# A change to a kernel

A Trainium2 kernel in raw Bass. Each change is traced through the code before it is run; then its result is given, and at the end why.

## The inputs

From the reference program:

~~~python
kernel_name = 'mk_xattn_seq_d2_seqx_r8_7bf2e2'
~~~

The reference program's inputs, by name, type and shape:

~~~text
x: float32 [4, 512, 160]
ctx_768: float32 [4, 77, 96]
L0_xattn_Wq: float32 [160, 160]
L0_xattn_Wk: float32 [96, 160]
L0_xattn_Wv: float32 [96, 160]
L0_xattn_Wq_ca: float32 [4, 160]
L0_xattn_Wk_ca: float32 [96, 160]
L0_xattn_Wv_ca: float32 [96, 160]
L0_xattn_Wout: float32 [160, 160]
L0_xattn_b_out: float32 [160]
L1_xattn_g1: float32 [160]
L1_xattn_be1: float32 [160]
L1_xattn_wq1: float32 [160, 1280]
L1_xattn_wk1: float32 [160, 1280]
L1_xattn_wv1: float32 [160, 1280]
L1_xattn_wo1: float32 [1280, 160]
L1_xattn_bo1: float32 [160]
L1_xattn_g2: float32 [160]
L1_xattn_be2: float32 [160]
L1_xattn_wq2: float32 [160, 1280]
L1_xattn_wk2: float32 [96, 1280]
L1_xattn_wv2: float32 [96, 1280]
L1_xattn_wo2: float32 [1280, 160]
L1_xattn_bo2: float32 [160]
L1_xattn_g3: float32 [160]
L1_xattn_be3: float32 [160]
L1_xattn_w_ff1: float32 [160, 1280]
L1_xattn_b_ff1: float32 [1280]
L1_xattn_w_ff2: float32 [640, 160]
L1_xattn_b_ff2: float32 [160]
~~~

## The kernel

This version passes the check below. Parts that the changes do not touch are left out, as marked.

~~~python
from contextlib import ExitStack
import numpy as np
import concourse.bass as bass
from concourse import mybir
F32 = mybir.dt.float32
F32R = mybir.dt.float32r
ALU = mybir.AluOpType
ACT = mybir.ActivationFunctionType
AX_X = mybir.AxisListType.X
B, S, D = 4, 512, 160
P = 128
QT = S // P
DT = D - P
SK, CTX = 77, 96
NCA = 4
SE = SK - NCA
H0, HD0, HP = 8, 20, 32
G = H0 * HP // P
HG = H0 // G
H1, HD = 20, 64
INNER = H1 * HD
NPAIR = H1 // 2
# ... lines 23 to 26 left out
SCALE1 = float(HD) ** -0.5
class Signal:
    def __init__(self, ctx, nc, name, per, credit=0, step=1):
        self.sem = ctx.enter_context(nc.semaphore(name))
        self.per, self.credit, self.step = per, credit, step
    def at(self, b, k):
        return (b * self.per + (k + 1) + self.credit) * self.step
def over_batches(eng, body):
    with eng.Fori(0, B - 1) as b:
        body(b, True)
    body(B - 1, False)
# ... lines 38 to 41 left out
        sb = lambda n, s, d=F32: ctx.enter_context(nc.sbuf_tensor(name + n, s, d))
        self.hat = sb("hat", [P, QT, D])
        self.full = sb("full", [P, S])
        self.full_tail = sb("full_tail", [DT, S])
# ... lines 46 to 49 left out
        self.half = sb("half", [P, QT])
        self.eps = sb("eps", [P, QT])
        self.rstd = sb("rstd", [P, QT])
        sig = lambda n, per, credit=0: Signal(ctx, nc, name + n, per, credit)
# ... lines 54 to 59 left out
        self.s_hat = sig("hat_made", QT)
        self.s_turned = sig("turned", 2, 2)
        self.s_full = sig("full_made", 2, 2)
        self.s_hi = sig("hi_made", 3, 3)
        self.s_lo = sig("lo_made", 2, 2)
class Norm:
    def __init__(self, store, i, gain, shift):
        self.before, self.gain, self.shift = i * B, gain, shift
        self.x, self.hat, self.full, self.full_tail = store.x, store.hat, store.full, store.full_tail
        self.hi, self.lo, self.tail, self.stats = store.hi, store.lo, store.tail, store.stats
        self.moments, self.veps, self.half, self.eps = store.moments, store.veps, store.half, store.eps
        self.rstd, self.s_stats, self.s_noted, self.s_moments = store.rstd, store.s_stats, store.s_noted, store.s_moments
        self.s_half, self.s_veps, self.s_rstd, self.s_hat = store.s_half, store.s_veps, store.s_rstd, store.s_hat
        self.s_turned, self.s_full, self.s_hi, self.s_lo = store.s_turned, store.s_full, store.s_hi, store.s_lo
# ... lines 74 to 77 left out
    def start_tensor(self, pe):
        pe.sem_inc(self.s_turned.sem, 2)
    def start_scalar(self, act):
        act.sem_inc(self.s_full.sem, 2)
        act.sem_inc(self.s_hi.sem, 3)
    def start_vector(self, dve):
        dve.sem_inc(self.s_lo.sem, 2)
    def statistics(self, dve, b):
        for q in range(QT):
            dve.bn_stats(self.stats[:, q, :], self.x[:, bass.ds(b * QT + q, 1), :].rearrange("p a d -> p (a d)")).then_inc(self.s_stats.sem, 1)
        dve.wait_ge(self.s_stats.sem, self.s_stats.at(self.before + b, QT - 1))
        dve.sem_inc(self.s_noted, 1)
        for q in range(QT):
            dve.bn_aggr(self.moments[:, q, :], self.stats[:, q, :]).then_inc(self.s_moments.sem, 1)
    def deviations(self, pool, b):
        pool.wait_ge(self.s_moments.sem, self.s_moments.at(self.before + b, QT - 1))
        pool.tensor_tensor(self.veps[:], self.moments[:, :, 1], self.eps[:], ALU.add).then_inc(self.s_veps.sem, 1)
        pool.wait_ge(self.s_veps.sem, self.s_veps.at(self.before + b, 0))
        pool.tensor_tensor(self.rstd[:], self.veps[:], self.half[:], ALU.pow).then_inc(self.s_rstd.sem, 1)
    def standardize(self, dve, b):
        dve.wait_ge(self.s_rstd.sem, self.s_rstd.at(self.before + b, 0))
        dve.wait_ge(self.s_turned.sem, self.s_turned.at(self.before + b, -1))
# ... lines 100 to 122 stand in the diff
        act.copy(self.hi[:], self.full[:]).then_inc(self.s_hi.sem, 1)
        act.wait_ge(self.s_full.sem, self.s_full.at(self.before + b, 1))
        act.copy(self.tail[0:DT, :], self.full_tail[:]).then_inc(self.s_hi.sem, 1)
        act.copy(self.tail[2 * DT:3 * DT, :], self.full_tail[:]).then_inc(self.s_hi.sem, 1)
    def scale_and_round(self, act, b, banks, operands_free):
        self.scale(act, b, banks)
        self.round(act, b, operands_free)
    def remainder(self, dve, b, operands_free):
        operands_free(dve)
        dve.wait_ge(self.s_hi.sem, self.s_hi.at(self.before + b, 0))
        dve.tensor_tensor(self.lo[:], self.full[:], self.hi[:].bitcast(F32), ALU.subtract).then_inc(self.s_lo.sem, 1)
        dve.wait_ge(self.s_hi.sem, self.s_hi.at(self.before + b, 1))
        dve.tensor_tensor(self.tail[DT:2 * DT, :], self.full_tail[:], self.tail[0:DT, :].bitcast(F32), ALU.subtract).then_inc(self.s_lo.sem, 1)
    def ready(self, pe, b):
        pe.wait_ge(self.s_hi.sem, self.s_hi.at(self.before + b, 2))
        pe.wait_ge(self.s_lo.sem, self.s_lo.at(self.before + b, 1))
    def project(self, pe, bank, w, c0, n=P):
        c = slice(c0, c0 + n)
        pe.matmul(bank, w.hi[:, c], self.hi[:], start=True, stop=False)
        pe.matmul(bank, w.hi[:, c], self.lo[:], start=False, stop=False)
        pe.matmul(bank, w.lo[:, c], self.hi[:], start=False, stop=False)
        return pe.matmul(bank, w.tail[:, c], self.tail[:], start=False, stop=True)
    def project_tokens(self, pe, bank, w, c0, q, n=P):
        c, t = slice(c0, c0 + n), slice(q * P, (q + 1) * P)
        pe.matmul(bank, self.hi[:, t], w.hi[:, c], start=True, stop=False)
        pe.matmul(bank, self.lo[:, t], w.hi[:, c], start=False, stop=False)
        pe.matmul(bank, self.hi[:, t], w.lo[:, c], start=False, stop=False)
        return pe.matmul(bank, self.tail[:, t], w.tail[:, c], start=False, stop=True)
class Raw:
    def __init__(self, ctx, nc, name):
        self.main = ctx.enter_context(nc.sbuf_tensor(name + "main", [P, INNER], F32))
        self.tail = ctx.enter_context(nc.sbuf_tensor(name + "tail", [3 * DT, INNER], F32))
class Split:
    LOADS, ROUNDED, REST = 4, 2, 2
    def __init__(self, ctx, nc, name):
        sb = lambda n, s: ctx.enter_context(nc.sbuf_tensor(name + n, s, F32R))
        self.hi, self.lo, self.tail = sb("hi", [P, INNER]), sb("lo", [P, INNER]), sb("tail", [3 * DT, INNER])
    @staticmethod
    def load(sp, w, raw, loaded):
        sp.dma_start(raw.main[:], w[0:P, :]).then_inc(loaded, 16)
        for r in range(3):
            sp.dma_start(raw.tail[r * DT:(r + 1) * DT, :], w[P:D, :]).then_inc(loaded, 16)
    def round(self, act, raw, c, rounded):
        act.copy(self.hi[:, c], raw.main[:, c]).then_inc(rounded, 1)
        act.copy(self.tail[:, c], raw.tail[:, c]).then_inc(rounded, 1)
    def rest(self, dve, raw, c, made):
        low = slice(2 * DT, 3 * DT)
# ... lines 170 to 209 stand in the diff
        s_qhi = sig("q_rounded", NPAIR)
        s_khi = sig("k_rounded", NPAIR)
# ... lines 212 to 372 stand in the diff
            for s in (s_vsb, s_exp, s_att, s_evac_act):
                act.sem_inc(s.sem, s.credit)
            def operands_free(b):
# ... lines 376 to 439 stand in the diff
            over_batches(act, batch)
        @block.vector
        def _(dve):
            for s in (s_qlo, s_klo, s_evac, s_x):
                dve.sem_inc(s.sem, s.credit)
            def operands_free(b):
                def wait(eng):
                    eng.wait_ge(s_v.sem, s_v.at(b, -1))
                return wait
# ... lines 449 to 512 stand in the diff
                    w_q.rest(dve, raw, every, s_rest)
                update(b)
# ... lines 515 to 545 stand in the diff
    w = lambda n: t["L0_xattn_" + n]
    with ExitStack() as ctx:
        sb = lambda n, s, d=F32: ctx.enter_context(nc.sbuf_tensor("ad_" + n, s, d))
        sig = lambda n, per, credit=0, step=1: Signal(ctx, nc, "ad_" + n, per, credit, step)
        N1 = 4
        HC = H0 * HP
        wq = sb("wq", [P, G, H0, HP])
        wo = sb("wo", [P, G, D])
        wk, wv, wk_ca, wv_ca = (sb(n, [CTX, H0, HP]) for n in ("wk", "wv", "wk_ca", "wv_ca"))
        wq_ca = sb("wq_ca", [NCA, H0, HP])
        b_o = sb("b_out", [P, D])
        expand = sb("expand", [CTX, S])
        own = sb("own", [H0 * NCA, HC])
        context = sb("context", [SK, CTX])
        tokens = sb("tokens", [NCA, CTX])
        x_pad = sb("x_pad", [P, QT, H0, HP])
        x_t = sb("x_t", [P, G, S])
        c_t = sb("c_t", [CTX, SK])
        c_rep = sb("c_rep", [CTX, H0, NCA])
        q_t = sb("q_t", [P, G, S])
# ... lines 566 to 570 left out
        probs = sb("probs", [P, QT, G, HG, SE])
        turned = sb("turned", [SE, 2, S])
# ... lines 573 to 580 left out
        top, total, inverse = (sb(n, [P, QT, H0]) for n in ("top", "total", "inverse"))
# ... lines 582 to 612 left out
        s_q = sig("q_copied", G)
# ... lines 614 to 622 left out
        s_max = sig("max_made", QT)
        s_sub = sig("shifted", QT)
        s_exp = sig("exp_made", QT)
        s_sum = sig("sum_made", QT)
        s_inv = sig("inverse_made", QT)
        s_norm = sig("probs_scaled", QT)
# ... lines 629 to 635 left out
        s_turn = sig("turned_made", H0, 1)
        s_evac = [sig(f"turned_copied{i}", H0 // 2, 1) for i in range(2)]
        s_pv = sig("pv_made", H0, 2)
        s_add2 = sig("adapter_added", G, G)
        s_heads = sig("heads_copied", G)
        s_o = sig("out_projected", 2, 1)
        s_x = sig("x_updated", QT, QT)
# ... lines 643 to 645 left out
        def _(sp):
            rows = t["ctx_768"]
# ... lines 648 to 660 left out
            to = lambda h: slice(HP * (h % HG), HP * (h % HG) + HD0)
# ... lines 662 to 678 left out
        def _(pe):
# ... lines 680 to 683 left out
            def turn_inputs(b):
# ... lines 685 to 687 left out
                for g in range(G):
                    for q in range(QT):
                        last = pe.transpose(banks[2 + g][:, q * P:(q + 1) * P], x_pad[:, q, g * HG:(g + 1) * HG, :].rearrange("p h c -> p (h c)"), ident[:])
                    last.then_inc(s_xturn.sem, 1)
            def project_context(b):
# ... lines 693 to 696 left out
                for g in range(G):
                    cols = slice(g * HG, (g + 1) * HG)
                    pe.matmul(b_k[:, g * SE:(g + 1) * SE], flat(wk[:, cols, :]), c_t[:, 0:SE], start=True, stop=True)
                    last = pe.matmul(b_k[:, G * SE + g * NCA:G * SE + (g + 1) * NCA], flat(wk_ca[:, cols, :]), c_t[:, SE:SK], start=True, stop=True)
# ... lines 701 to 704 left out
            def project_queries(b):
                pe.wait_ge(s_wq, 16 * H0)
                pe.wait_ge(s_xt.sem, s_xt.at(b, G - 1))
                for g in range(G):
                    for k in range(G):
                        last = pe.matmul(banks[2 + g], flat(wq[:, k, g * HG:(g + 1) * HG, :]), x_t[:, k, :], start=(k == 0), stop=(k == G - 1))
# ... lines 711 to 714 left out
            def batch(b, more):
# ... lines 716 to 721 left out
                def scores(q):
# ... lines 723 to 728 left out
                    for g in range(G):
                        last = pe.matmul(banks[5 + g][:, 0:HG * SE], q_t[:, g, q * P:(q + 1) * P], k_diag[:, g, :, :].rearrange("p h k -> p (h k)"),
                                         start=True, stop=True)
                    last.then_inc(s_s.sem, 1)
                def turns1(h):
# ... lines 734 to 736 left out
                    for k in range(QT):
                        last = pe.transpose(banks[2 + h % 2][:, k * CTX:(k + 1) * CTX], probs1[:, h % N1, k * P:(k + 1) * P], ident[0:CTX, 0:CTX])
                    last.then_inc(s_turn1.sem, 1)
                def pv1(h):
                    g, j = divmod(h, HG)
                    pe.wait_ge(s_evac1.sem, s_evac1.at(b, h))
                    for k in range(QT):
                        last = pe.matmul(banks[7][j * HP:(j + 1) * HP, g * CTX:(g + 1) * CTX], x_pad[:, k, h, :], turned1[:, h % 2, k, :],
# ... lines 745 to 755 left out
                def turns(h):
# ... lines 757 to 761 left out
                    for q in range(QT):
                        last = pe.transpose(banks[2 + h % 2][0:SE, q * P:(q + 1) * P], probs[:, q, h // HG, h % HG, :], ident[:])
                    last.then_inc(s_turn.sem, 1)
                def pv(h):
                    g, j = divmod(h, HG)
                    pe.wait_ge(s_evac[h % 2].sem, s_evac[h % 2].at(b, h // 2))
                    pe.matmul(banks[g][j * HP:(j + 1) * HP, :], v[:, h * HP:(h + 1) * HP], turned[:, h % 2, :],
                              start=True, stop=False, skip_group_check=True).then_inc(s_pv.sem, 1)
                turns(0)
                pe.wait_ge(s_hs1.sem, s_hs1.at(b, 0))
                for g in range(G):
                    for k in range(G):
                        last = pe.matmul(banks[7][:, g * CTX:(g + 1) * CTX], flat(wq[:, k, g * HG:(g + 1) * HG, :]), hs1[:, k, :], start=(k == 0), stop=(k == G - 1))
# ... lines 775 to 936 left out
                def inverses(q):
                    dve.wait_ge(s_exp.sem, s_exp.at(b, q))
                    dve.tensor_reduce(total[:, q, :], heads_of(q), AX_X, ALU.add).then_inc(s_sum.sem, 1)
                    dve.wait_ge(s_sum.sem, s_sum.at(b, q))
                    dve.reciprocal(inverse[:, q, :], total[:, q, :]).then_inc(s_inv.sem, 1)
                def copy_turned(h):
                    dve.wait_ge(s_turn.sem, s_turn.at(b, h))
                    dve.wait_ge(s_pv.sem, s_pv.at(b, h - 2))
                    dve.tensor_copy(turned[:, h % 2, :], banks[2 + h % 2][0:SE, :]).then_inc(s_evac[1].sem, 1)
# ... lines 946 to 1019 left out
def crossattn(nc, x, ident, ln, next_ln, ctx_t, w_q, w_k, w_v, w_o, bias_o, banks, next_w, next_parts, raw, later):
    BUFS = 5
    LN_AT = 3
    SPLIT_AT = 7
    with ExitStack() as ctx:
        sb = lambda n, s, d=F32: ctx.enter_context(nc.sbuf_tensor("ca_" + n, s, d))
        sig = lambda n, per, credit=0, step=1: Signal(ctx, nc, "ca_" + n, per, credit, step)
# ... lines 1027 to 1030 left out
        probs = sb("probs", [P, BUFS, QT, 2, SK])
        turned = sb("turned", [SK, 2, S])
        att = sb("att", [P, NPAIR, S])
        top = sb("top", [P, BUFS, 2 * QT])
        total = sb("total", [P, BUFS, 2 * QT])
        inverse = sb("inverse", [P, BUFS, 2 * QT])
        b_proj, b_kv, b_turn, b_out = banks[0], banks[1], banks[2:4], banks[4:6]
        b_scores = banks.pair(6)
# ... lines 1039 to 1044 left out
        s_q = sig("q_projected", NPAIR, 2)
# ... lines 1046 to 1048 left out
        s_scores = sig("scores_made", NPAIR, BUFS)
        s_max = sig("max_made", NPAIR)
        s_sub = sig("shifted", NPAIR, 2)
        s_exp = sig("exp_made", NPAIR)
        s_sum = sig("sum_made", NPAIR)
        s_inv = sig("inverse_made", NPAIR)
        s_norm = sig("probs_scaled", NPAIR)
        s_turn = sig("turned_made", 2 * NPAIR, 2 * BUFS)
        s_evac = sig("turned_copied", 2 * NPAIR, 2)
        s_pv = sig("pv_made", 2 * NPAIR, 2 * BUFS)
        s_att = sig("att_copied", NPAIR, 2)
        s_o = sig("out_projected", 2, 2)
        s_bias = sig("bias_added", 1)
        s_x = sig("x_updated", QT, QT)
        s_raw, s_later = (ctx.enter_context(nc.semaphore(f"ca_{n}_loaded")) for n in ("raw", "later"))
# ... lines 1064 to 1066 left out
        def following(b, more):
            return (ln, b + 1, b + 1) if more else (next_ln, b + 1, 0)
# ... lines 1069 to 1084 left out
            def turn_norm(norm, b, nb):
                def bank_free(i):
                    if i == 0:
                        pe.wait_ge(s_qsb.sem, s_qsb.at(b, -1))
                    else:
                        pe.wait_ge(s_ksb.sem, s_ksb.at(b, -1))
                norm.turn(pe, nb, ident, b_ln, bank_free)
            def project(b, j):
                if j == 0:
                    ln.ready(pe, b)
                    pe.wait_ge(s_ctx.sem, s_ctx.at(b, 0))
                pe.wait_ge(s_qsb.sem, s_qsb.at(b, j - 1))
                ln.project(pe, b_proj, w_q, j * P).then_inc(s_q.sem, 1)
                pe.wait_ge(s_ksb.sem, s_ksb.at(b, 3 * j - 1))
                pe.matmul(b_kv[:, 0:SK], w_k[:, j * P:(j + 1) * P], ctx_b[:], start=True, stop=True)
                pe.matmul(b_kv[0:SK, P:2 * P], ctx_b[:], w_v[:, j * P:(j + 1) * P], start=True, stop=True).then_inc(s_kv.sem, 1)
            def scores(b, j):
                pe.wait_ge(s_qsb.sem, s_qsb.at(b, j))
                pe.wait_ge(s_ksb.sem, s_ksb.at(b, 3 * j + 2))
                pe.wait_ge(s_sub.sem, s_sub.at(b, j - 1))
                for q in range(QT):
                    last = pe.matmul(b_scores[:, q // 2, (q % 2) * 2 * SK:(q % 2 + 1) * 2 * SK], q_sb[:, j % BUFS, q * P:(q + 1) * P],
                                     k_diag[:, j % BUFS, :, :], start=True, stop=True)
                last.then_inc(s_scores.sem, 1)
            def turns(b, j):
                pe.wait_ge(s_norm.sem, s_norm.at(b, j))
                for e in range(2):
                    pe.wait_ge(s_evac.sem, s_evac.at(b, 2 * j + e - 2))
                    for q in range(QT):
                        last = pe.transpose(b_turn[e][0:SK, q * P:(q + 1) * P], probs[:, j % BUFS, q, e, :], ident[:])
                    last.then_inc(s_turn.sem, 1)
# ... lines 1116 to 1162 left out
            def exps(b, j):
                act.wait_ge(s_sub.sem, s_sub.at(b, j))
                p = probs[:, j % BUFS, :, :, :].rearrange("p a b c -> p (a b c)")
                act.activation(p, p, ACT.Exp).then_inc(s_exp.sem, 1)
            def copy_turned(b, j):
                for e in range(2):
                    act.wait_ge(s_turn.sem, s_turn.at(b, 2 * j + e))
                    act.wait_ge(s_pv.sem, s_pv.at(b, 2 * j + e - 2))
                    act.copy(turned[:, e, :], b_turn[e][0:SK, :]).then_inc(s_evac.sem, 1)
            def copy_att(b, j):
                act.wait_ge(s_pv.sem, s_pv.at(b, 2 * j + 1))
                act.wait_ge(s_o.sem, s_o.at(b, -1))
                act.copy(att[:, j, :], b_out[j % 2]).then_inc(s_att.sem, 1)
# ... lines 1176 to 1269 left out
            def scale(b, j):
                p = probs[:, j % BUFS, :, :, :].rearrange("p q e k -> p (q e) k")
                pool.wait_ge(s_inv.sem, s_inv.at(b, j))
                pool.tensor_tensor(p, p, inverse[:, j % BUFS, :].unsqueeze(2).broadcast_to([P, 2 * QT, SK]), ALU.mult).then_inc(s_norm.sem, 1)
# ... lines 1274 to 1289 left out
        sb = lambda n, s, d=F32: ctx.enter_context(nc.sbuf_tensor("ff_" + n, s, d))
        sig = lambda n, per, credit=0, step=1: Signal(ctx, nc, "ff_" + n, per, credit, step)
        gate = sb("gate", [P, 2, S])
        h = sb("h", [P, NF, S])
        b_gate, b_a, b_out, b_ln = banks[0:2], banks[2:4], banks[4:6], banks[6:8]
# ... lines 1295 to 1298 left out
        s_o = sig("out_projected", 2, 1)
        s_bias = sig("bias_added", 1)
        s_x = sig("x_updated", QT, QT)
# ... lines 1302 to 1308 left out
            def turn_norm(b):
                ln.turn(pe, b, ident, b_ln, lambda i: pe.wait_ge(ln.s_full.sem, ln.s_full.at(ln.before + b, i - 2)))
# ... lines 1311 to 1374 left out
            def batch(b, more):
                if more:
                    ln.deviations(pool, b + 1)
                pool.wait_ge(ln.s_hat.sem, ln.s_hat.at(ln.before + b, QT - 1))
                xt = x[:, bass.ds(b * QT, QT), :]
                pool.tensor_tensor(xt, xt, bias_o[:].unsqueeze(1).broadcast_to([P, QT, D]), ALU.add).then_inc(s_bias.sem, 1)
# ... lines 1381 to 1396 left out
    def pair(self, i):
        return self.psum[:, i:i + 2, :]
def build(nc, t, out):
    w = lambda n: t["L1_xattn_" + n]
    with ExitStack() as ctx:
        psum = ctx.enter_context(nc.psum_tensor("banks", [P, 8, 512], F32))
        banks = Banks(psum)
        keep = lambda n, s, d=F32: ctx.enter_context(nc.sbuf_tensor(n, s, d))
        x = keep("x", [P, B * QT, D])
        ident = keep("ident", [P, P])
        ctx_t = keep("ctx_t", [CTX, B, SK])
        bias = {n: keep(n, [P, D]) for n in ("bo1", "bo2")}
# ... lines 1409 to 1411 left out
        raw = Raw(ctx, nc, "raw_")
# ... lines 1413 to 1417 left out
        for name, to in gains.items():
# ... lines 1419 to 1442 left out
~~~

## The check

Each version is built for the chip and then run in the instruction-level simulator with its race detector on. The run must end, and the outputs must be finite and agree with the reference within bounds. A version can fail by a data race, a semaphore race, a deadlock, NaN or inf, wrong values, a read of memory that it has not written, or a refusal by the build. The simulator fills memory that was never written with NaN and refuses most reads of bytes that still belong to an earlier tile.

## Change 1, to the kernel above

~~~diff
--- before.py
+++ after.py
@@ -100,23 +100,31 @@
         for q in range(QT):
             dve.tensor_scalar(self.hat[:, q, :], self.x[:, bass.ds(b * QT + q, 1), :].rearrange("p a d -> p (a d)"),
                               self.moments[:, q, 0:1], self.rstd[:, q:q + 1], ALU.subtract, ALU.mult).then_inc(self.s_hat.sem, 1)
+    def turn_main(self, pe, b, ident, bank, bank_free):
+        pe.wait_ge(self.s_hat.sem, self.s_hat.at(self.before + b, QT - 1))
+        bank_free()
+        for q in range(QT):
+            last = pe.transpose(bank[:, q * P:(q + 1) * P], self.hat[:, q, 0:P], ident[:])
+        last.then_inc(self.s_turned.sem, 1)
+    def turn_tail(self, pe, b, ident, bank, bank_free):
+        bank_free()
+        for q in range(QT):
+            last = pe.transpose(bank[0:DT, q * P:(q + 1) * P], self.hat[:, q, P:D], ident[:])
+        last.then_inc(self.s_turned.sem, 1)
     def turn(self, pe, b, ident, banks, bank_free):
-        pe.wait_ge(self.s_hat.sem, self.s_hat.at(self.before + b, QT - 1))
-        bank_free(0)
-        for q in range(QT):
-            last = pe.transpose(banks[0][:, q * P:(q + 1) * P], self.hat[:, q, 0:P], ident[:])
-        last.then_inc(self.s_turned.sem, 1)
-        bank_free(1)
-        for q in range(QT):
-            last = pe.transpose(banks[1][0:DT, q * P:(q + 1) * P], self.hat[:, q, P:D], ident[:])
-        last.then_inc(self.s_turned.sem, 1)
-    def scale(self, act, b, banks):
+        self.turn_main(pe, b, ident, banks[0], lambda: bank_free(0))
+        self.turn_tail(pe, b, ident, banks[1], lambda: bank_free(1))
+    def scale_main(self, act, b, bank):
         act.wait_ge(self.s_turned.sem, self.s_turned.at(self.before + b, 0))
         act.wait_ge(self.s_lo.sem, self.s_lo.at(self.before + b, -1))
         act.wait_ge(self.s_hi.sem, self.s_hi.at(self.before + b, -1))
-        act.activation(self.full[:], banks[0], ACT.Identity, bias=self.shift[:, 0:1], scale=self.gain[:, 0:1]).then_inc(self.s_full.sem, 1)
+        act.activation(self.full[:], bank, ACT.Identity, bias=self.shift[:, 0:1], scale=self.gain[:, 0:1]).then_inc(self.s_full.sem, 1)
+    def scale_tail(self, act, b, bank):
         act.wait_ge(self.s_turned.sem, self.s_turned.at(self.before + b, 1))
-        act.activation(self.full_tail[:], banks[1][0:DT, :], ACT.Identity, bias=self.shift[0:DT, 1:2], scale=self.gain[0:DT, 1:2]).then_inc(self.s_full.sem, 1)
+        act.activation(self.full_tail[:], bank[0:DT, :], ACT.Identity, bias=self.shift[0:DT, 1:2], scale=self.gain[0:DT, 1:2]).then_inc(self.s_full.sem, 1)
+    def scale(self, act, b, banks):
+        self.scale_main(act, b, banks[0])
+        self.scale_tail(act, b, banks[1])
     def round(self, act, b, operands_free):
         operands_free(act)
         act.wait_ge(self.s_full.sem, self.s_full.at(self.before + b, 0))
@@ -170,40 +178,30 @@
         dve.tensor_tensor(self.lo[:, c], raw.main[:, c], self.hi[:, c].bitcast(F32), ALU.subtract).then_inc(made, 1)
         dve.tensor_tensor(self.tail[low, c], raw.tail[low, c], self.tail[low, c].bitcast(F32), ALU.subtract).then_inc(made, 1)
 def selfattn(nc, x, ident, ln, next_ln, w_q, w_k, w_v, w_o, bias_o, banks, next_w_q, raw):
-    LEAD, LAG = 10, 2
-    NB = H1 * QT
-    PAIRB = 2 * QT
+    NU = NPAIR * QT
+    LEAD = 5
     V_BUF = (0, 1, 2, 0, 1)
     V_BEFORE = (3 - 5, 4 - 5, 2 - 5, 0, 1)
-    PS = 4
-    TS = 4
-    LN_AT = 37
-    TURN_AT = (NPAIR - 3) * PAIRB + 1
-    PROJECT, ROUND, REST = (20, 19, 16), (19, 18, 15), (18, 17)
-    START = {1: (1, 0), 2: (1, 1), 3: (1, 2), 8: (2, 0), 9: (2, 1)}
-    def step_at(n, ahead):
-        for what, a in enumerate(ahead):
-            j, off = divmod(n + a, PAIRB)
-            if off == 0:
-                return j, what
-        return None
-    def product_of(n):
-        return n // 2
+    RING = 8
+    LN_AT = 12
+    TURN_MAIN, TURN_TAIL, ROUND_AT = 23, 27, 31
+    START = {0: (1, 0), 1: (1, 1), 2: (1, 2)}
+    def part_at(u):
+        j, what = u // QT + 2, u % QT
+        return (j, what) if what < 3 else None
     with ExitStack() as ctx:
         sb = lambda n, s, d=F32: ctx.enter_context(nc.sbuf_tensor("sa_" + n, s, d))
         sig = lambda n, per, credit=0, step=1: Signal(ctx, nc, "sa_" + n, per, credit, step)
-        q_stack = sb("q_stack", [P, 2, 2, S], F32R)
-        k_stack = sb("k_stack", [P, 2, 2, 2, S], F32R)
-        q_parts = sb("q_parts", [P, 2, S], F32R)
-        k_parts = sb("k_parts", [P, 2, S], F32R)
+        q_parts = sb("q_parts", [P, 2, 2, S], F32R)
+        k_parts = sb("k_parts", [P, 2, 2, S], F32R)
         v = sb("v", [P, 3, QT, 2 * P])
-        probs = sb("probs", [P, PS, QT, S])
-        turned = sb("turned", [P, TS, S])
+        probs = sb("probs", [P, 2, 2, QT, S])
+        turned = sb("turned", [P, 2, 2, S])
         att = sb("att", [P, NPAIR, S])
-        negmax = sb("negmax", [P, 4 * QT])
-        total = sb("total", [P, 4 * QT])
-        inverse = sb("inverse", [P, 4 * QT])
-        b_scores, b_turn, b_out, b_proj = banks[0:2], banks[2:4], banks[4:6], banks[6:8]
+        negmax = sb("negmax", [P, RING, 2])
+        total = sb("total", [P, RING, 2])
+        inverse = sb("inverse", [P, RING, 2])
+        b_scores, b_turn, b_out, b_proj = [banks.pair(0), banks.pair(2)], banks[4:6], banks[6], banks[7]
         s_q = sig("q_projected", NPAIR, 2)
         s_k = sig("k_projected", NPAIR, 2)
         s_v = sig("v_projected", NPAIR, 2)
@@ -212,161 +210,134 @@
         s_qlo = sig("q_rest", NPAIR, 2)
         s_klo = sig("k_rest", NPAIR, 2)
         s_vsb = sig("v_copied", NPAIR, 2)
-        s_stack = [sig(f"stacked{i}", NPAIR // 2, 0, 8 * 16) for i in range(2)]
-        s_scores = sig("scores_made", NB, 8 * QT)
-        s_max = sig("max_made", NB)
-        s_exp = sig("exp_made", NB, 4 * QT)
-        s_inv = sig("inverse_made", NB)
-        s_norm = sig("probs_scaled", NB)
+        s_scores = sig("scores_made", NU, 2 * QT)
+        s_max = sig("max_made", NU)
+        s_exp = sig("exp_made", 2 * NU, 4)
+        s_inv = sig("inverse_made", NU)
+        s_norm = sig("probs_scaled", 2 * NU)
         s_noted = ctx.enter_context(nc.semaphore("sa_inverse_noted"))
-        s_noted_sp = ctx.enter_context(nc.semaphore("sa_parts_noted"))
-        s_turn = sig("turned_made", NB, 4 * QT)
-        s_evac = sig("turned_copied", NB * 3 // 4, 3)
-        s_evac_act = sig("turned_copied_act", NB // 4, 1)
-        s_pv = sig("pv_made", NB // 2, 6 * QT)
-        s_att = sig("att_copied", NPAIR, 2)
+        s_turn = sig("turned_made", 2 * NU, 4 * QT)
+        s_evac = sig("turned_copied", NU * 3 // 2, 3)
+        s_evac_act = sig("turned_copied_act", NU // 2, 1)
+        s_pv = sig("pv_made", NU, 6 * QT)
+        s_att = sig("att_copied", NPAIR, 1)
         s_o = sig("out_projected", 2, 2)
         s_bias = sig("bias_added", 1)
-        s_x = sig("x_updated", QT, QT)
+        s_x = sig("x_updated", 2, 2)
         s_next, s_rounded, s_rest = (ctx.enter_context(nc.semaphore("sa_next_w_q_" + n)) for n in ("loaded", "rounded", "rest"))
         every = slice(0, INNER)
         def following(b, more):
             return (ln, b + 1, b + 1) if more else (next_ln, b + 1, 0)
-        def wait_turned_copied(eng, b, n):
-            g, k = divmod(n, 4)
-            if k == 3:
-                eng.wait_ge(s_evac_act.sem, s_evac_act.at(b, g))
+        def wait_turned_copied(eng, b, u, e):
+            if u % 2 == 1 and e == 1:
+                eng.wait_ge(s_evac_act.sem, s_evac_act.at(b, u // 2))
             else:
-                eng.wait_ge(s_evac.sem, s_evac.at(b, 3 * g + k))
+                eng.wait_ge(s_evac.sem, s_evac.at(b, 3 * (u // 2) + u % 2 * 2 + e))
         block = ctx.enter_context(nc.Block())
         @block.sync
         def _(sp):
-            def stack(b, j):
-                s = j % 2
-                places = [(e, slice(e * HD, (e + 1) * HD), half, slice(half * HD, (half + 1) * HD)) for e in range(2) for half in range(2)]
-                sp.wait_ge(s_scores.sem, s_scores.at(b, PAIRB * (j - 1) - 1))
-                sp.sem_inc(s_noted_sp, 1)
-                sp.wait_ge(s_qlo.sem, s_qlo.at(b, j))
-                for e, rows, half, to in places:
-                    sp.dma_start(q_stack[to, s, e, :].bitcast(F32), q_parts[rows, half, :].bitcast(F32)).then_inc(s_stack[s].sem, 16)
-                sp.sem_inc(s_noted_sp, 1)
-                sp.wait_ge(s_klo.sem, s_klo.at(b, j))
-                for e, rows, half, to in places:
-                    sp.dma_start(k_stack[to, s, e, :, :].bitcast(F32), k_parts[rows, :, :].bitcast(F32)).then_inc(s_stack[s].sem, 16)
-            for j in range(3):
-                stack(0, j)
-            def batch(b, more):
-                for j in range(3, NPAIR):
-                    stack(b, j)
-                if more:
-                    for j in range(3):
-                        stack(b + 1, j)
-                else:
-                    sp.wait_ge(s_q.sem, s_q.at(b, NPAIR - 1))
-                    w_q.load(sp, next_w_q, raw, s_next)
-            over_batches(sp, batch)
+            sp.wait_ge(s_q.sem, s_q.at(B - 1, NPAIR - 1))
+            w_q.load(sp, next_w_q, raw, s_next)
         @block.tensor
         def _(pe):
             for s in (s_q, s_k, s_v, s_scores, s_turn, s_pv, s_o):
                 pe.sem_inc(s.sem, s.credit)
-            def turn_norm(norm, b, nb):
-                def bank_free(i):
-                    if i == 0:
-                        pe.wait_ge(s_vsb.sem, s_vsb.at(b, -1))
-                    else:
-                        pe.wait_ge(s_klo.sem, s_klo.at(b, -1))
-                norm.turn(pe, nb, ident, b_proj, bank_free)
             def project(b, j, what):
                 if j == 0 and what == 0:
                     ln.ready(pe, b)
                 if what == 0:
-                    if j > 0:
-                        pe.wait_ge(s_vsb.sem, s_vsb.at(b, j - 1))
-                    ln.project(pe, b_proj[0], w_q, j * P).then_inc(s_q.sem, 1)
+                    pe.wait_ge(s_vsb.sem, s_vsb.at(b, j - 1))
+                    ln.project(pe, b_proj, w_q, j * P).then_inc(s_q.sem, 1)
                 elif what == 1:
-                    if j > 0:
-                        pe.wait_ge(s_klo.sem, s_klo.at(b, j - 1))
-                    ln.project(pe, b_proj[1], w_k, j * P).then_inc(s_k.sem, 1)
+                    pe.wait_ge(s_qlo.sem, s_qlo.at(b, j))
+                    ln.project(pe, b_proj, w_k, j * P).then_inc(s_k.sem, 1)
                 else:
-                    pe.wait_ge(s_qlo.sem, s_qlo.at(b, j))
+                    pe.wait_ge(s_klo.sem, s_klo.at(b, j))
                     for t in range(2):
-                        last = ln.project_tokens(pe, b_proj[0][:, t * 2 * P:(t + 1) * 2 * P], w_v, j // 2 * 2 * P, j % 2 * 2 + t, 2 * P)
+                        last = ln.project_tokens(pe, b_proj[:, t * 2 * P:(t + 1) * 2 * P], w_v, j // 2 * 2 * P, j % 2 * 2 + t, 2 * P)
                     last.then_inc(s_v.sem, 1)
-            def scores(b, n):
-                h, q = divmod(n, QT)
-                j, e = divmod(h, 2)
-                if n % PAIRB == 0:
-                    pe.wait_ge(s_stack[j % 2].sem, s_stack[j % 2].at(b, j // 2))
-                pe.wait_ge(s_exp.sem, s_exp.at(b, n - 2))
-                lhs = q_stack[:, j % 2, e, q * P:(q + 1) * P]
-                bank = b_scores[n % 2]
-                pe.matmul(bank, lhs, k_stack[:, j % 2, e, 0, :], start=True, stop=False)
-                pe.matmul(bank, lhs, k_stack[:, j % 2, e, 1, :], start=False, stop=True).then_inc(s_scores.sem, 1)
-            def turns(b, n):
-                j, i = divmod(n, PAIRB)
-                k, e = divmod(i, 2)
-                h = 2 * j + e
+            def scores(b, u):
+                j, q = divmod(u, QT)
+                if q == 0:
+                    pe.wait_ge(s_klo.sem, s_klo.at(b, j))
+                pe.wait_ge(s_exp.sem, s_exp.at(b, 2 * u - 3))
+                bank = b_scores[u % 2]
+                for i, (a, c) in enumerate(((0, 0), (1, 0), (0, 1))):
+                    for e in range(2):
+                        rows = slice(e * HD, (e + 1) * HD)
+                        last = pe.matmul(bank[:, e, :], q_parts[rows, j % 2, a, q * P:(q + 1) * P], k_parts[rows, j % 2, c, :],
+                                         start=(i == 0), stop=(i == 2))
+                last.then_inc(s_scores.sem, 1)
+            def turns(b, u):
+                j, k = divmod(u, QT)
                 if k == 0:
-                    pe.wait_ge(s_norm.sem, s_norm.at(b, QT * h + QT - 1))
-                wait_turned_copied(pe, b, n - 2)
-                for q in range(QT):
-                    last = pe.transpose(b_turn[n % 2][:, q * P:(q + 1) * P], probs[:, h % PS, q, k * P:(k + 1) * P], ident[:])
-                last.then_inc(s_turn.sem, 1)
-            def pv(b, n):
-                j, i = divmod(n, PAIRB)
-                k, e = divmod(i, 2)
-                if e == 0:
-                    return
-                wait_turned_copied(pe, b, n - 1)
-                wait_turned_copied(pe, b, n)
+                    pe.wait_ge(s_norm.sem, s_norm.at(b, 2 * QT * j + 2 * QT - 1))
+                for e in range(2):
+                    if u == 0:
+                        pe.wait_ge(s_x.sem, s_x.at(b, e - 2))
+                    wait_turned_copied(pe, b, u - 1, e)
+                    for q in range(QT):
+                        last = pe.transpose(b_turn[e][:, q * P:(q + 1) * P], probs[:, j % 2, e, q, k * P:(k + 1) * P], ident[:])
+                    last.then_inc(s_turn.sem, 1)
+            def pv(b, u):
+                j, k = divmod(u, QT)
+                for e in range(2):
+                    wait_turned_copied(pe, b, u, e)
                 if k == 0:
                     pe.wait_ge(s_vsb.sem, s_vsb.at(b, j | 1))
-                    if j >= 2:
-                        pe.wait_ge(s_att.sem, s_att.at(b, j - 2))
-                    else:
-                        pe.wait_ge(s_x.sem, s_x.at(b, 2 * j - 1 - QT + 2))
+                    pe.wait_ge(s_att.sem, s_att.at(b, j - 1))
                 for e in range(2):
                     c = j % 2 * P + e * HD
-                    last = pe.matmul(b_out[j % 2][e * HD:(e + 1) * HD, :], v[:, V_BUF[j // 2], k, c:c + HD],
-                                     turned[:, (n - 1 + e) % TS, :], start=(k == 0), stop=(k == QT - 1))
+                    last = pe.matmul(b_out[e * HD:(e + 1) * HD, :], v[:, V_BUF[j // 2], k, c:c + HD],
+                                     turned[:, u % 2, e, :], start=(k == 0), stop=(k == QT - 1))
                 last.then_inc(s_pv.sem, 1)
-            def project_out(b, q, first, end):
+            def project_out(q, first, end):
                 for j in range(first, end):
-                    pe.wait_ge(s_att.sem, s_att.at(b, max(j, NPAIR - 2)))
-                    last = pe.matmul(b_out[q // 2][:, q % 2 * D:(q % 2 + 1) * D], att[:, j, q * P:(q + 1) * P],
+                    last = pe.matmul(b_turn[q // 2][:, q % 2 * D:(q % 2 + 1) * D], att[:, j, q * P:(q + 1) * P],
                                      w_o[:, j, :], start=(j == 0), stop=(j == NPAIR - 1))
-                if q % 2 == 1:
-                    last.then_inc(s_o.sem, 1)
+                return last
             for what in range(3):
                 project(0, 0, what)
-            for n in range(LEAD):
-                if n in START:
-                    project(0, *START[n])
-                scores(0, n)
-            def batch(b, more):
-                for n in range(NB):
-                    m = n + LEAD
-                    if m < NB:
+            for u in range(LEAD):
+                scores(0, u)
+                if u in START:
+                    project(0, *START[u])
+            def batch(b, more):
+                for u in range(NU):
+                    m = u + LEAD
+                    if m < NU:
                         scores(b, m)
                     elif more:
-                        scores(b + 1, m - NB)
-                    if n >= LAG:
-                        pv(b, n - LAG)
-                    turns(b, n)
-                    if step_at(n, PROJECT):
-                        j, what = step_at(n, PROJECT)
+                        scores(b + 1, m - NU)
+                    if u >= 1:
+                        pv(b, u - 1)
+                    turns(b, u)
+                    norm, _, nb = following(b, more)
+                    if u == TURN_MAIN + 1:
+                        pe.wait_ge(norm.s_full.sem, norm.s_full.at(norm.before + nb, 0))
+                    if u == TURN_TAIL + 1:
+                        pe.wait_ge(norm.s_full.sem, norm.s_full.at(norm.before + nb, 1))
+                    if part_at(u):
+                        j, what = part_at(u)
                         if j < NPAIR:
                             project(b, j, what)
                         elif more:
                             project(b + 1, j - NPAIR, what)
-                    if n == TURN_AT:
-                        turn_norm(*following(b, more))
-                project_out(b, 0, 0, 4)
-                for n in range(NB - LAG, NB):
-                    pv(b, n)
-                project_out(b, 0, 4, NPAIR)
-                for q in range(1, QT):
-                    project_out(b, q, 0, NPAIR)
+                    if u == TURN_MAIN:
+                        norm.turn_main(pe, nb, ident, b_proj, lambda: pe.wait_ge(s_vsb.sem, s_vsb.at(b, u // QT + 2)))
+                    if u == TURN_TAIL:
+                        norm.turn_tail(pe, nb, ident, b_proj, lambda: pe.wait_ge(s_vsb.sem, s_vsb.at(b, u // QT + 2)))
+                wait_turned_copied(pe, b, NU - 1, 0)
+                pe.wait_ge(s_att.sem, s_att.at(b, NPAIR - 2))
+                project_out(0, 0, NPAIR - 2)
+                pv(b, NU - 1)
+                project_out(0, NPAIR - 2, NPAIR - 1)
+                project_out(2, 0, NPAIR - 1)
+                pe.wait_ge(s_att.sem, s_att.at(b, NPAIR - 1))
+                project_out(0, NPAIR - 1, NPAIR)
+                project_out(1, 0, NPAIR).then_inc(s_o.sem, 1)
+                project_out(2, NPAIR - 1, NPAIR)
+                project_out(3, 0, NPAIR).then_inc(s_o.sem, 1)
             over_batches(pe, batch)
         @block.scalar
         def _(act):
@@ -376,64 +347,65 @@
                 def wait(eng):
                     eng.wait_ge(s_v.sem, s_v.at(b, -1))
                 return wait
-            def round_part(b, j, what, first=False):
+            def round_part(b, j, what):
                 if what == 0:
                     act.wait_ge(s_q.sem, s_q.at(b, j))
-                    if j >= 1 or not first:
-                        act.wait_ge(s_stack[(j - 1) % 2].sem, s_stack[(j - 1) % 2].at(b, (j - 1) // 2))
-                    act.activation(q_parts[:, 0, :], b_proj[0], ACT.Copy, scale=SCALE1).then_inc(s_qhi.sem, 1)
+                    act.wait_ge(s_scores.sem, s_scores.at(b, QT * (j - 1) - 1))
+                    act.activation(q_parts[:, j % 2, 0, :], b_proj, ACT.Copy, scale=SCALE1).then_inc(s_qhi.sem, 1)
                 elif what == 1:
                     act.wait_ge(s_k.sem, s_k.at(b, j))
-                    act.copy(k_parts[:, 0, :], b_proj[1]).then_inc(s_khi.sem, 1)
+                    act.copy(k_parts[:, j % 2, 0, :], b_proj).then_inc(s_khi.sem, 1)
                 else:
                     act.wait_ge(s_v.sem, s_v.at(b, j))
                     act.wait_ge(s_pv.sem, s_pv.at(b, 2 * QT * (V_BEFORE[j // 2] + 1) - 1))
-                    act.copy(v[:, V_BUF[j // 2], j % 2 * 2:j % 2 * 2 + 2, :].rearrange("p a c -> p (a c)"), b_proj[0]).then_inc(s_vsb.sem, 1)
-            def exps(b, n):
-                h, q = divmod(n, QT)
-                c = n % (4 * QT)
-                act.wait_ge(s_max.sem, s_max.at(b, n))
+                    act.copy(v[:, V_BUF[j // 2], j % 2 * 2:j % 2 * 2 + 2, :].rearrange("p a c -> p (a c)"), b_proj).then_inc(s_vsb.sem, 1)
+            def exps(b, u):
+                j, q = divmod(u, QT)
+                act.wait_ge(s_max.sem, s_max.at(b, u))
                 if q == 0:
-                    act.wait_ge(s_turn.sem, s_turn.at(b, (h - PS) // 2 * PAIRB + PAIRB - 2 + h % 2))
-                act.activation(probs[:, h % PS, q, :], b_scores[n % 2], ACT.Exp, bias=negmax[:, c:c + 1],
-                               accum_out=total[:, c:c + 1]).then_inc(s_exp.sem, 1)
+                    act.wait_ge(s_turn.sem, s_turn.at(b, 2 * QT * (j - 1) - 1))
+                for e in range(2):
+                    act.activation(probs[:, j % 2, e, q, :], b_scores[u % 2][:, e, :], ACT.Exp, bias=negmax[:, u % RING, e:e + 1],
+                                   accum_out=total[:, u % RING, e:e + 1]).then_inc(s_exp.sem, 1)
             def copy_att(b, j):
                 act.wait_ge(s_pv.sem, s_pv.at(b, QT * j + QT - 1))
                 act.wait_ge(s_o.sem, s_o.at(b, -1))
-                act.copy(att[:, j, :], b_out[j % 2]).then_inc(s_att.sem, 1)
-            def copy_turned(b, n):
-                act.wait_ge(s_turn.sem, s_turn.at(b, n))
-                act.wait_ge(s_pv.sem, s_pv.at(b, product_of(n - TS)))
-                act.copy(turned[:, n % TS, :], b_turn[n % 2]).then_inc(s_evac_act.sem, 1)
+                act.copy(att[:, j, :], b_out).then_inc(s_att.sem, 1)
+            def copy_turned(b, u):
+                act.wait_ge(s_turn.sem, s_turn.at(b, 2 * u + 1))
+                act.wait_ge(s_pv.sem, s_pv.at(b, u - 2))
+                act.copy(turned[:, u % 2, 1, :], b_turn[1]).then_inc(s_evac_act.sem, 1)
             for what in range(3):
-                round_part(0, 0, what, first=True)
-            for n in range(LEAD):
-                if n in START:
-                    round_part(0, *START[n])
-                exps(0, n)
-            def batch(b, more):
-                for n in range(NB):
-                    m = n + LEAD
-                    if m < NB:
+                round_part(0, 0, what)
+            for u in range(LEAD):
+                exps(0, u)
+                if u in START:
+                    round_part(0, *START[u])
+            def batch(b, more):
+                for u in range(NU):
+                    m = u + LEAD
+                    if m < NU:
                         exps(b, m)
                     elif more:
-                        exps(b + 1, m - NB)
-                    if n % 4 == 3:
-                        copy_turned(b, n)
-                    if step_at(n, ROUND):
-                        j, what = step_at(n, ROUND)
+                        exps(b + 1, m - NU)
+                    if u % QT == 0 and u > 0:
+                        copy_att(b, u // QT - 1)
+                    if u % 2 == 1:
+                        copy_turned(b, u)
+                    if part_at(u):
+                        j, what = part_at(u)
                         if j < NPAIR:
                             round_part(b, j, what)
                         elif more:
                             round_part(b + 1, j - NPAIR, what)
-                    if n % PAIRB == LAG + 1 and n > PAIRB:
-                        copy_att(b, n // PAIRB - 1)
                     norm, _, nb = following(b, more)
-                    if n == TURN_AT:
-                        norm.scale(act, nb, b_proj)
-                    if n == TURN_AT + 1:
+                    if u == TURN_MAIN:
+                        norm.scale_main(act, nb, b_proj)
+                    if u == TURN_TAIL:
+                        norm.scale_tail(act, nb, b_proj)
+                    if u == ROUND_AT - 1:
                         norm.round(act, nb, operands_free(b + 1))
-                    if not more and n == NB - 10:
+                    if not more and u == NU - 5:
                         act.wait_ge(s_next, 16 * Split.LOADS)
                         w_q.round(act, raw, every, s_rounded)
                 copy_att(b, NPAIR - 1)
@@ -449,64 +421,62 @@
             def rest(b, j, what):
                 if what == 0:
                     dve.wait_ge(s_qhi.sem, s_qhi.at(b, j))
-                    dve.scalar_tensor_tensor(out=q_parts[:, 1, :], in0=b_proj[0], scalar=SCALE1, in1=q_parts[:, 0, :].bitcast(F32),
+                    dve.scalar_tensor_tensor(out=q_parts[:, j % 2, 1, :], in0=b_proj, scalar=SCALE1, in1=q_parts[:, j % 2, 0, :].bitcast(F32),
                                              op0=ALU.mult, op1=ALU.subtract).then_inc(s_qlo.sem, 1)
                 else:
                     dve.wait_ge(s_khi.sem, s_khi.at(b, j))
-                    dve.tensor_tensor(k_parts[:, 1, :], b_proj[1], k_parts[:, 0, :].bitcast(F32), ALU.subtract).then_inc(s_klo.sem, 1)
-            def maxima(b, n):
-                c = n % (4 * QT)
-                dve.wait_ge(s_scores.sem, s_scores.at(b, n))
-                dve.tensor_reduce(negmax[:, c:c + 1], b_scores[n % 2], AX_X, ALU.max, negate=True).then_inc(s_max.sem, 1)
-            def inverses(b, n):
-                c = n % (4 * QT)
-                dve.wait_ge(s_exp.sem, s_exp.at(b, n))
-                dve.reciprocal(inverse[:, c:c + 1], total[:, c:c + 1]).then_inc(s_inv.sem, 1)
-            def copy_turned(b, n):
-                dve.wait_ge(s_turn.sem, s_turn.at(b, n))
-                dve.wait_ge(s_pv.sem, s_pv.at(b, product_of(n - TS)))
-                dve.tensor_copy(turned[:, n % TS, :], b_turn[n % 2]).then_inc(s_evac.sem, 1)
+                    dve.tensor_tensor(k_parts[:, j % 2, 1, :], b_proj, k_parts[:, j % 2, 0, :].bitcast(F32), ALU.subtract).then_inc(s_klo.sem, 1)
+            def maxima(b, u):
+                dve.wait_ge(s_scores.sem, s_scores.at(b, u))
+                dve.tensor_reduce(negmax[:, u % RING, :], b_scores[u % 2], AX_X, ALU.max, negate=True).then_inc(s_max.sem, 1)
+            def inverses(b, u):
+                dve.wait_ge(s_exp.sem, s_exp.at(b, 2 * u + 1))
+                dve.reciprocal(inverse[:, u % RING, :], total[:, u % RING, :]).then_inc(s_inv.sem, 1)
+            def copy_turned(b, u, e):
+                dve.wait_ge(s_turn.sem, s_turn.at(b, 2 * u + e))
+                dve.wait_ge(s_pv.sem, s_pv.at(b, u - 2))
+                dve.tensor_copy(turned[:, u % 2, e, :], b_turn[e]).then_inc(s_evac.sem, 1)
             def update(b):
                 for half in range(2):
                     dve.wait_ge(s_o.sem, s_o.at(b, half))
                     if half == 0:
                         dve.wait_ge(s_bias.sem, s_bias.at(b, 0))
-                    for t in range(2):
-                        xt = x[:, bass.ds(b * QT + 2 * half + t, 1), :].rearrange("p a d -> p (a d)")
-                        dve.tensor_tensor(xt, b_out[half][:, t * D:(t + 1) * D], xt, ALU.add).then_inc(s_x.sem, 1)
+                    xt = x[:, bass.ds(b * QT + 2 * half, 2), :].rearrange("p a d -> p (a d)")
+                    dve.tensor_tensor(xt, b_turn[half][:, 0:2 * D], xt, ALU.add).then_inc(s_x.sem, 1)
             for what in range(2):
                 rest(0, 0, what)
-            for n in range(LEAD):
-                if n in START and START[n][1] < 2:
-                    rest(0, *START[n])
-                maxima(0, n)
-                if n >= 1:
-                    inverses(0, n - 1)
-            def batch(b, more):
-                for n in range(NB):
-                    m = n + LEAD
-                    if m < NB:
+            for u in range(LEAD):
+                maxima(0, u)
+                if u in START and START[u][1] < 2:
+                    rest(0, *START[u])
+                if u >= 1:
+                    inverses(0, u - 1)
+            def batch(b, more):
+                for u in range(NU):
+                    m = u + LEAD
+                    if m < NU:
                         maxima(b, m)
                     elif more:
-                        maxima(b + 1, m - NB)
-                    if m - 1 < NB:
+                        maxima(b + 1, m - NU)
+                    if m - 1 < NU:
                         inverses(b, m - 1)
                     elif more:
-                        inverses(b + 1, m - 1 - NB)
-                    if n % 4 != 3:
-                        copy_turned(b, n)
-                    if step_at(n, REST):
-                        j, what = step_at(n, REST)
-                        if j < NPAIR:
+                        inverses(b + 1, m - 1 - NU)
+                    copy_turned(b, u, 0)
+                    if u % 2 == 0:
+                        copy_turned(b, u, 1)
+                    if part_at(u):
+                        j, what = part_at(u)
+                        if what < 2 and j < NPAIR:
                             rest(b, j, what)
-                        elif more:
+                        elif what < 2 and more:
                             rest(b + 1, j - NPAIR, what)
                     norm, _, nb = following(b, more)
-                    if n == LN_AT:
+                    if u == LN_AT:
                         norm.statistics(dve, nb)
-                    if n == LN_AT + 4:
+                    if u == LN_AT + 2:
                         norm.standardize(dve, nb)
-                    if n == TURN_AT + 2:
+                    if u == ROUND_AT:
                         norm.remainder(dve, nb, operands_free(b + 1))
                 if not more:
                     dve.wait_ge(s_rounded, Split.ROUNDED)
@@ -515,31 +485,31 @@
             over_batches(dve, batch)
         @block.gpsimd
         def _(pool):
-            def scale(b, n):
-                h, q = divmod(n, QT)
-                c = n % (4 * QT)
-                pool.wait_ge(s_inv.sem, s_inv.at(b, n))
+            def scale(b, u):
+                j, q = divmod(u, QT)
+                pool.wait_ge(s_inv.sem, s_inv.at(b, u))
                 pool.sem_inc(s_noted, 1)
-                pool.tensor_scalar(probs[:, h % PS, q, :], probs[:, h % PS, q, :], inverse[:, c:c + 1], 1.0,
-                                   ALU.mult, ALU.mult).then_inc(s_norm.sem, 1)
+                for e in range(2):
+                    pool.tensor_scalar(probs[:, j % 2, e, q, :], probs[:, j % 2, e, q, :], inverse[:, u % RING, e:e + 1], 1.0,
+                                       ALU.mult, ALU.mult).then_inc(s_norm.sem, 1)
             def add_bias(b):
                 pool.wait_ge(ln.s_hat.sem, ln.s_hat.at(ln.before + b, QT - 1))
                 xt = x[:, bass.ds(b * QT, QT), :]
                 pool.tensor_tensor(xt, xt, bias_o[:].unsqueeze(1).broadcast_to([P, QT, D]), ALU.add).then_inc(s_bias.sem, 1)
             add_bias(0)
-            for n in range(LEAD - 1):
-                scale(0, n)
-            def batch(b, more):
-                for n in range(NB):
-                    m = n + LEAD - 1
-                    if m < NB:
+            for u in range(LEAD - 1):
+                scale(0, u)
+            def batch(b, more):
+                for u in range(NU):
+                    m = u + LEAD - 1
+                    if m < NU:
                         scale(b, m)
                     elif more:
-                        scale(b + 1, m - NB)
-                    if n == LN_AT + 2:
+                        scale(b + 1, m - NU)
+                    if u == LN_AT + 1:
                         norm, _, nb = following(b, more)
                         norm.deviations(pool, nb)
-                    if more and n == LN_AT + 8:
+                    if more and u == LN_AT + 4:
                         add_bias(b + 1)
             over_batches(pool, batch)
 def adapter(nc, t, x, ident, ctx_t, banks, splits, later, next_ln):
~~~

### Trace

1. Hunks, in order.
 - `Norm.turn` and `scale` are split into `turn_main`/`turn_tail` and `scale_main`/`scale_tail`, on one bank each (`s_hat`, `s_turned`, `s_full`).
 - Constants: units u = 4j+q, `NU` = 40, `LEAD` = 5. `q_stack`/`k_stack` go; `q_parts`/`k_parts` become rings of two.
 - Banks: scores pairs 0-1 and 2-3, turns 4 and 5, `b_out` 6, `b_proj` 7.
 - Signals are recounted; the SP stacking DMAs, `s_stack` and `s_noted_sp` go.
 - PE, ACT, DVE and Pool loops run per unit; the output projection moves from `b_out` to `b_turn`.

2. Norm split. The printed `turn` and `scale` still run main then tail with the same waits, so other callers keep their order. `turn_tail` has no `s_hat` wait, but `turn_main` waits for `QT - 1` earlier on the same PE queue.

3. Scores banks. `scores(u)` waits `s_exp.at(b, 2 * u - 3)`, the second exp of unit u-2, the previous user of pair u%2. Trip 0: at(0,-3) = 2, under the credit 4. Trip 2: index 1, value 6, both exps of unit 0. For b=1, u=0 the index means 77, unit 38 of the batch before. The maximum read precedes the exp through `s_max`, so VectorE and ScalarE never meet in a bank.

4. Do the two row tiles (rows 0-63 and 64-127) collide in PSUM? The Trainium skill's PSUM page forbids different row tiles writing one bank at once. Here `bank[:, e, :]` puts e=0 in the pair's first bank and e=1 in its second, so each bank only sees one row tile. The `start`/`stop` groups interleave in separate banks, and start partitions 0 and 64 are legal tile positions. The products are hi·hi, lo·hi and hi·lo; lo·lo is dropped, which is second order.

5. `q_parts`/`k_parts` rings. With the DMA waits gone, what protects slot j%2? `round_part` waits `s_scores.at(b, QT * (j - 1) - 1)`, the last unit of pair j-2. j=0: -5 gives 4, under credit 8; j=1: 8; j=2: index 3. The k copy follows on ACT, and DVE follows through `s_qhi`/`s_khi`. At iteration u=4(j-2) index u+3 is needed and PE has issued u+5. Readers wait `s_klo` j, made in iteration u+1, before `scores(4j)` at u+3. Closed.

6. Bank 7 is now single. q waits `s_vsb` j-1, k waits `s_qlo` j, v waits `s_klo` j; each is the last reader of the previous content, and VectorE reads only after ScalarE's hi copy. The norm turn at u=23 waits `s_vsb` for 23//4+2 = 7, projected at u=22; u=24 waits `s_full` 0 before q of pair 8. The tail at u=27 waits pair 8, projected at u=26, and u=28 waits `s_full` 1. `part_at(23)` and `part_at(27)` are None, so nothing interposes.

7. Could PE at u=24 and ACT at u=23 wait on each other? ACT 23 does `exps(28)`, which needs scores 28 (PE 23) and turns through unit 23 (PE 23, before `turn_main`). It then does `copy_turned(23)` and `scale_main`. Nothing asks for PE 24.

8. `probs`. `exps` at q=0 waits `s_turn.at(b, 2 * QT * (j - 1) - 1)`, all turns of pair j-2. At ACT iteration u=4j-5 this is `turns(u)` itself. PE reaches it after `scores(u+5)`, which needs the exp of u+3, and after `pv(u-1)`, where u-1 is even, so both copies are DVE's. No cycle. `turns(4j)` needs units to 4j+3 scaled; Pool does 4j+3 in iteration 4j-1, after DVE's inverse in that iteration.

9. Rings of 8 for `total`, `inverse` and `negmax`. Unit u+8 lies two pairs later. Its exp follows turns of u's pair, which waited for `s_norm` of the whole pair, hence for `s_inv` and Pool's read. `negmax` is rewritten after scores u+8, which waited for exp u+6. Does anything remain unordered? No.

10. Turn banks and `turned`. DVE indices for an even/odd couple are 3g, 3g+1, 3g+2, matching `3 * (u // 2) + u % 2 * 2 + e`; ACT takes odd u with e=1. u=-1: `s_evac` index -1 and `s_evac_act` index -1, within credits 3 and 1, and equal to u=39 of the previous batch. Copies wait `s_pv` u-2 for the two-slot ring; pv waits both copies.

11. `b_out`. `pv` at k=0 waits `s_att` j-1; ACT copies att j-1 at iteration 4j after pv(4j-1), issued by PE in iteration 4j, while pv(4j) comes at 4j+1. The two output halves occupy partitions 0-63 and 64-127, different quadrants, so their `start` flags clear separately.

12. `project_out` in banks 4 and 5. Bank 4 is free after `wait_turned_copied(39, 0)`; bank 5 after `pv(39)` has waited for both copies. q=1 starts only after q=0's j=9, and q=3 after q=2's, so the second `start` in each bank clears bits of a finished group. `update` reads `[:, 0:2 * D]`, 320 columns matching the two x rows. The next batch's `turns(0)` waits `s_x` e-2, with credit 2. `copy_att` waits `s_o` -1 before overwriting `att`. Closed.

13. V and norm operands. v pairs 6 and 8 need pv 7 and 15; `V_BEFORE` gives those indices, and b+1's group 0 at u=34 needs pv 31, issued at 32. `norm.round` at ACT 30 comes after v of pair 9, awaited by `operands_free`; `remainder` is at DVE 31, `ready` at PE 32. Statistics 12, deviations 13 and standardize 14 depend only on earlier iterations.

14. Startup and weights. PE: `scores(0)`, q of pair 1, `scores(1)`, k, `scores(2)`, v; ACT and DVE follow the same order, and `scores(4)` finds `s_klo` of pair 1. SP waits `s_q.at(3, 9)` = 42, the final total of 40 plus credit 2; `w_q` is rewritten only after that load. SBUF shrinks.

15. Forecast: the riskiest new access is the norm turn in shared bank 7, closed by `s_vsb` at 23//4+2 and the `s_full` waits at u=24 and u=28. The K=64 row-tile scores come next, closed by a bank per half. No fault was found, so a pass is expected.

Verdict before the run: it passes the check (chance of passing: 83 in 100).

### Result

The version passed the check. It also gave the right result on a Trainium2 chip.

## Why change 1 passed

A near version failed with a data race:

~~~text
PsumBankConflict: PSUM bank conflict (core 0): PE WRITE(banks) and the earlier Activation READ(banks) both use PSUM bank 7, partitions 0-31, and nothing orders them: the earlier instruction is Activation instruction #269 and engine PE is only synchronized with Activation instructions through #268.
Prior Instruction I-4500 : ACT Activation wait:S[ln_hi_made]>=R[Activation_tmp_4497] out=[dt.float32@ln_full_set:[[512, 128], [1, 512]]] in=[dt.float32@banks_set+3584:[[4096, 128], [1, 512]], dt.float32@be1_set:[[2, 128], [1, 1]], dt.float32@g1_set:[[2, 128], [1, 1]], 0] func=ActivationFunctionType.Identity  update:S[ln_full_made]++1
[cut]
~~~

From that version to this one:

~~~diff
--- before.py
+++ after.py
@@ -313,4 +313,9 @@
                         pv(b, u - 1)
                     turns(b, u)
+                    norm, _, nb = following(b, more)
+                    if u == TURN_MAIN + 1:
+                        pe.wait_ge(norm.s_full.sem, norm.s_full.at(norm.before + nb, 0))
+                    if u == TURN_TAIL + 1:
+                        pe.wait_ge(norm.s_full.sem, norm.s_full.at(norm.before + nb, 1))
                     if part_at(u):
                         j, what = part_at(u)
@@ -319,5 +324,4 @@
                         elif more:
                             project(b + 1, j - NPAIR, what)
-                    norm, _, nb = following(b, more)
                     if u == TURN_MAIN:
                         norm.turn_main(pe, nb, ident, b_proj, lambda: pe.wait_ge(s_vsb.sem, s_vsb.at(b, u // QT + 2)))
~~~

The place most likely to break is bank 7. `b_proj` is now the single bank `banks[7]`, shared by the projections and the next norm's transposes. At u=23 PE runs `norm.turn_main` into it and ScalarE reads it in `scale_main`. At u=24 `part_at` gives `(8, 0)`, and `project` waits only `s_vsb.at(b, j - 1)`, the v copy of pair 7. ScalarE made that copy before `scale_main`, so it cannot cover the read. `pv(b, 23)` waits for ScalarE's `copy_turned(b, 23)`, which is issued just before `scale_main` and covers no more.

The line that closes it is `pe.wait_ge(norm.s_full.sem, norm.s_full.at(norm.before + nb, 0))` at `TURN_MAIN + 1`, placed before `project`. Its twin at `TURN_TAIL + 1` guards the tail read.

The near version lacks both. Its message names a ScalarE Identity read at `banks_set+3584` (3584/512 = bank 7) that writes `ln_full_set`: this is `scale_main`. PE was synchronized only through #268, likely `copy_turned`, and the read is #269. The PE write is not named; the q projection of pair 8 is likely.

The deciding rule, from the message and the PSUM page of the Trainium skill, is that two engines may not use one bank on the same partitions unordered.

The trace in hindsight. The forecast was right. Step 6 decided it: it took the shared bank 7 through u=23, 24, 27 and 28 and named the `s_full` waits, the very lines the near version lacks. Step 7 checked that the added wait cannot close a cycle with ScalarE. The recount agrees: 23//4+2 = 7, 27//4+2 = 8, 30+10+2 = 42 for `s_q.at(3, 9)`. Step 6 did not say why the older `s_vsb` wait falls short, which the near run shows. The run and the chip result settle the doubts of steps 4 and 12 about row tiles and the output groups for this program.

To carry over. When a change folds several uses into one PSUM bank, list each reader of each content and check that the next writer's wait covers that reader, and not only an earlier copy on the same engine.
